# State-space mixer, routed experts, attention and an MLP over token tiles

A Trainium2 kernel in raw Bass, and a series of changes to it. Each change is traced through the code, then its result is given.

The kernel keeps a batch of tokens in SBUF as tiles of 128 rows and takes them through a mixer, a routed expert layer, attention and an MLP, with a normalisation after each. For the experts, Pool scatters token rows into `xd` by `idx`, SP streams them through `xin` and `ob`, and PE, Activation and DVE work on pairs of blocks in a software pipeline whose expert numbers PE reads from `tab`. Pool then gathers the results from `od` into slots, and DVE adds them weighted by `wk`. For attention, SP writes bf16 parts to DRAM, loads them back as stacks in `qst` and `kst`, and announces each head group through `stack_ready`. Every order between engines comes from explicit semaphores: compute adds 1 and each DMA adds 16.

## The inputs

The reference program's inputs, by name, type and shape:

~~~text
L0_attn_x: float32 [4, 512, 128]
L0_attn_A_log: float32 [1, 1, 64]
L0_attn_Dmat: float32 [64, 128]
L0_attn_W_in: float32 [256, 128]
L0_attn_b_in: float32 [256]
L0_attn_W_xp: float32 [64, 128]
L0_attn_b_xp: float32 [64]
L0_attn_W_out: float32 [128, 128]
L0_attn_b_out: float32 [128]
L0_attn_gamma: float32 [128]
L0_attn_beta: float32 [128]
L0_ffn_gate_w: float32 [64, 128]
L0_ffn_gate_bias: float32 [64]
L0_ffn_Wg: float32 [64, 88, 128]
L0_ffn_Wu: float32 [64, 88, 128]
L0_ffn_Wd: float32 [64, 128, 88]
L0_ffn_Sg: float32 [176, 128]
L0_ffn_Su: float32 [176, 128]
L0_ffn_Sd: float32 [128, 176]
L1_attn_Wq: float32 [128, 128]
L1_attn_bq: float32 [128]
L1_attn_Wk: float32 [128, 128]
L1_attn_bk: float32 [128]
L1_attn_Wv: float32 [128, 128]
L1_attn_bv: float32 [128]
L1_attn_Wo: float32 [128, 128]
L1_attn_bo: float32 [128]
L1_ffn_k0: bool [256, 512]
L1_ffn_k1: bool [512, 512]
L1_ffn_k2: bool [512, 128]
L1_ffn_s0: float32 []
L1_ffn_s1: float32 []
L1_ffn_s2: float32 []
~~~

## The kernel

This version passes the check below. Parts that the changes do not touch are left out, as marked.

~~~python
from contextlib import ExitStack
import concourse.bass as bass
from concourse import mybir
P = 128
ALU = mybir.AluOpType
ACT = mybir.ActivationFunctionType
F32 = mybir.dt.float32
BF16 = mybir.dt.bfloat16
U8 = mybir.dt.uint8
U32 = mybir.dt.uint32
I32 = mybir.dt.int32
AX_X = mybir.AxisListType.X
EPS = 1e-5
ROUTED_SCALE = 2.5
HEADS = 16
GROUPS = 8
GROUPS_KEPT = 4
TOP_K = 8
def build(nc, x, a_log, dmat, w_in, b_in, w_xp, b_xp, w_out, b_out, gamma, beta,
          gate_w, gate_bias, w_gu, w_d, w_sh, w_shd, w_qkv, b_qk, b_v, w_o, b_o, k0, k1, k2, s012, ident, out):
    B, L, M = x.shape
    T = B * L
    NT = T // P
    TB = L // P
    S = dmat.shape[0]
    E = gate_w.shape[1]
    EG = E // GROUPS
    I2 = w_gu.shape[2]
    I = I2 // 2
    KI = 96
    TILES = (NT * 3 // 8, NT - NT * 3 // 8)
    FIRST = (0, TILES[0])
    BODY = 16
    BLOCKS = [-(-(n * P * TOP_K + E * (P - 1)) // (P * BODY)) * BODY for n in TILES]
    BODIES = [n // BODY for n in BLOCKS]
    NB = sum(BLOCKS)
    NPAIR = NB // 2
    COLS = [-(-n // P) for n in BLOCKS]
    HT = NT // 2
    AHEAD = 8
    HD = M // HEADS
    HG = 4
    GB = HEADS // HG
    NGR = B * GB
    SCALE = float(M) ** -0.5
    TURN_IN, QK_IN, V_IN = {3: 2, 6: 3}, {4: 2, 7: 3}, {5: 2, 8: 3}
    HEAD_GROUPS = 10
    STACKS_AT = (0, 0, 6, 9)
    COMBINED = {-2: (6, 7), 0: (8, 9), 1: (10,), 2: (11,), 3: (12,), 4: (13,), 5: (14, 15)}
    NP = 3
    ND = NP * HD
    KD = NP * ND
    KS = KD + NP
    PARTS = (NP, 2 * NP - 1)
    F = k1.shape[0]
    FC = F // P
    with ExitStack() as ctx:
        def sb(name, shape, dt=F32):
            return ctx.enter_context(nc.sbuf_tensor(name, shape, dt))
        def sem(name):
            return ctx.enter_context(nc.semaphore(name))
        xt = sb("xt", [P, NT, M])
        xT = sb("xT", [P, T])
        tmp = sb("tmp", [P, NT, M])
# ... lines 65 to 130 left out
        SH = 2 * HEADS
# ... lines 132 to 137 left out
        gb = big[:, 2:4].rearrange("p a (s k m) -> p (a s) k m", k=TOP_K, m=M)
        gb2 = arena[:, 2 * half:2 * half + 3 * TOP_K * M].rearrange("p (s k m) -> p s k m", k=TOP_K, m=M)
        late_slot = big[:, 1, T - TOP_K * M:T].rearrange("p (k m) -> p k m", m=M)
        vt = big[:, 0].rearrange("p (i m c) -> p i m c", i=NGR, m=TB)
        ot = big[:, 1].rearrange("p (t m) -> p t m", t=NT)
        otg = big[:, 1].rearrange("p (b m g c) -> p b m g c", b=B, m=TB, g=GB)
        ering = big[:, 2:4].rearrange("p a (s n) -> p (a s) n", n=L)
        kf = arena[:, 2 * half:2 * half + 3 * TOP_K * M].bitcast(BF16)
        w0 = kf[:, 0:F]
        w1 = kf[:, F:F + FC * F].rearrange("p (c n) -> p c n", c=FC)
        w2 = kf[:, F + FC * F:F + FC * F + FC * M].rearrange("p (c n) -> p c n", c=FC)
        mlp = arena[:, 0:2 * half].bitcast(BF16)
        assert 3 * NP * T <= 2 * half * 2 and FC * L == T
        xp = mlp[:, 0:NP * T].rearrange("p (c n) -> p c n", c=NP)
        h1, h2 = (mlp[:, NP * T * a:NP * T * (a + 1)].rearrange("p (c k n) -> p c k n", c=NP, k=FC) for a in (1, 2))
        hid, rest = (big[:, a].rearrange("p (c n) -> p c n", c=FC) for a in (0, 2))
        qf, qr, oT = (t[:].rearrange("p t e -> p (t e)").rearrange("p (o n) -> p o n", o=2) for t in (sc, ra, ch))
        parts = places[:].rearrange("p a n -> p (a n)").rearrange("p (o c n) -> p o c n", o=2, c=NP)
        vs = keep[:].rearrange("p t e -> p (t e)").rearrange("p (k m h c) -> p k m h c", k=2, m=TB, h=HG)
        mx = sb("mx", [P, 2, HG * TB])
        mr = sb("mr", [P, 2, HG * TB])
        mp = sb("mp", [P, 2, P // (HG * TB), HG * TB], BF16)
        zeros = sb("zeros", [P, 4 * M])
        mT = sb("mT", [NP * HG * TB, 2, P], BF16)
        rc = sb("rc", [P, TB, HG])
        def banks_of(f):
            banks = -(-E * TILES[f] // 512)
            return [slice(E // banks * c, E // banks * (c + 1)) for c in range(banks)]
        def back_slot(t):
            n = t - FIRST[1]
            return (late_slot if n % 4 == 3 else gb2[:, n % 4]), g2_in[n % 4], 16 * TOP_K * (n // 4 + 1)
        ps = ctx.enter_context(nc.psum_tensor("ps", [P, 8, 512], F32))
        xd, od = ([nc.dram_tensor(f"{n}{f}", (BLOCKS[f] * P, M), F32, kind="Internal").ap() for f in range(2)] for n in ("xd", "od"))
        scr = [nc.dram_tensor(f"scr{o}", (B, PARTS[o], HD, HEADS, L), BF16, kind="Internal").ap() for o in range(2)]
        one_rows = nc.dram_tensor("one_rows", (NP, HEADS * L), BF16, kind="Internal").ap()
        s_idf = sem("s_idf")
        s_x = [sem(f"s_x{q}") for q in range(B)]
        s_w, s_we, s_wa = sem("s_w"), sem("s_we"), sem("s_wa")
        s_idb, s_const, s_decay = sem("s_idb"), sem("s_const"), sem("s_decay")
        s_st, s_rstd, s_v, s_p, s_xn = sem("s_st"), sem("s_rstd"), sem("s_v"), sem("s_p"), sem("s_xn")
        s_tr, s_trs = sem("s_tr"), sem("s_trs")
        s_xz, s_xzs, s_u, s_h = sem("s_xz"), sem("s_xzs"), sem("s_u"), sem("s_h")
        s_y, s_ys, s_yo, s_xb = sem("s_y"), sem("s_ys"), sem("s_yo"), sem("s_xb")
        s_lg, s_lgs = sem("s_lg"), sem("s_lgs")
        s_zero = [sem(f"s_zero{f}") for f in range(2)]
        s_zeros, s_cum, s_pos, s_idx, s_eid, s_tab = (sem(n) for n in ("s_zeros", "s_cum", "s_pos", "s_idx", "s_eid", "s_tab"))
        ld, stq, g_in = ([sem(f"{n}{r}") for r in range(4)] for n in ("ld", "stq", "g_in"))
        s_sc, g2_in = ([sem(f"{n}{r}") for r in range(k)] for n, k in (("s_sc", 2), ("g2_in", 4)))
        rows_back, comb, s_wk = sem("rows_back"), sem("comb"), sem("s_wk")
        xt_ready, x_copied, s_sh = sem("xt_ready"), sem("x_copied"), sem("s_sh")
        gu_ready, sg_ready, hm_ready = sem("gu_ready"), sem("sg_ready"), sem("hm_ready")
        th_ready, th_copied, d_ready, acc_done = sem("th_ready"), sem("th_copied"), sem("d_ready"), sem("acc_done")
        s_qk, s_qks, s_part = sem("s_qk"), sem("s_qks"), sem("s_part")
        s_pw = [sem(f"s_pw{o}") for o in range(2)]
        s_stk = [sem(f"s_stk{r}") for r in range(2 * GB)]
        s_ones, s_one_rows, s_vv, s_vvs = sem("s_ones"), sem("s_one_rows"), sem("s_vv"), sem("s_vvs")
        stack_ready = sem("stack_ready")
        s1_ready, s1_free, split_done = sem("s1_ready"), sem("s1_free"), sem("split_done")
        mT_ready, mT_copied, max_in = sem("mT_ready"), sem("mT_copied"), sem("max_in")
        s2_ready, exp_ready, pv_done = sem("s2_ready"), sem("exp_ready"), sem("pv_done")
        vs_ready, o_evac, o_turn, o_norm = sem("vs_ready"), sem("o_evac"), sem("o_turn"), sem("o_norm")
        rc_done, s_vs = sem("rc_done"), sem("s_vs")
        s_pr, s_kf, s_f, s_fs, s_out, s_r = sem("s_pr"), sem("s_kf"), sem("s_f"), sem("s_fs"), sem("s_out"), sem("s_r")
        s_fo, s_hid, s_rest, s_mid, s_xp = sem("s_fo"), sem("s_hid"), sem("s_rest"), sem("s_mid"), sem("s_xp")
        block = ctx.enter_context(nc.Block())
        tiled = "b (t p) m -> p (b t) m"
        def write_parts(sp, b):
            for o in range(2):
                sp.wait_ge(s_part, 2 * b + o + 1)
                for c in range(PARTS[o]):
                    sp.dma_start(scr[o][b, c].rearrange("d h n -> h d n"), parts[:, o, c % NP]).then_inc(s_pw[o], 16)
        def load_stack(sp, i):
            b, g = i // GB, i % GB
            hd = HG * (i % (2 * GB))
            for o, stack in enumerate((qst, kst)):
                sp.wait_ge(s_pw[o], 16 * PARTS[o] * (b + 1))
                for a in range(NP):
                    c = o * a
                    sp.dma_start(stack[ND * a:ND * a + ND, hd:hd + HG, :].rearrange("p h n -> p (h n)"),
                                 scr[o][b, c:c + NP, :, HG * g:HG * g + HG].rearrange("c d h n -> (c d) (h n)")).then_inc(s_stk[i % (2 * GB)], 16)
        def stacked(sp, i):
            sp.wait_ge(s_stk[i % (2 * GB)], 16 * 2 * NP * (i // (2 * GB) + 1))
            sp.sem_inc(stack_ready, 1)
        @block.sync
        def _(sp):
            sp.dma_start(idf[:], ident).then_inc(s_idf, 16)
            for q in range(B):
                sp.dma_start(xt[:, TB * q:TB * q + TB, :], x.rearrange(tiled, p=P)[:, TB * q:TB * q + TB, :]).then_inc(s_x[q], 16)
            for dst, src in ((w_in_s[:], w_in), (w_xp_s[:], w_xp), (dmat_s[0:S], dmat), (dmat_s[S:2 * S], dmat),
                             (w_out_s[:], w_out), (gamma_s[:], gamma), (beta_s[:], beta), (b_in_s[:], b_in),
                             (b_xp_s[0:S], b_xp), (b_xp_s[S:2 * S], b_xp), (decay[0:S], a_log), (decay[S:2 * S], a_log),
# ... lines 229 to 231 left out
            def clear_rows(f):
                sp.dma_start(xd[f].rearrange("(p b c) m -> p b (c m)", p=P, c=4),
                             zeros[:].unsqueeze(1).broadcast_to([P, BLOCKS[f] // 4, 4 * M])).then_inc(s_zero[f], 16)
# ... lines 235 to 248 left out
                sp.dma_start(dst, src).then_inc(s_wa, 16)
            sp.wait_ge(s_const, 1)
            sp.dma_start(one_rows.rearrange("c (p n) -> c p n", n=P // 2).rearrange("c p n -> (c p) n").rearrange("(p a) n -> p a n", p=P),
                         onesb[:, 0:P // 2].unsqueeze(1).broadcast_to([P, NP * HEADS * L // (P * (P // 2)), P // 2])).then_inc(s_one_rows, 16)
            for f in range(2):
                sp.wait_ge(s_eid, f + 1)
                for c in range(COLS[f]):
                    at, n = AHEAD + f * BLOCKS[0] + P * c, min(P, BLOCKS[f] - P * c)
                    sp.dma_start(tab[0:1, at:at + n], eid[0:n, f * COLS[0] + c:f * COLS[0] + c + 1]).then_inc(s_tab, 16)
            sp.wait_ge(s_sc[0], 16 * TILES[0] * TOP_K)
            xq, oq = ([a.rearrange("(q j p) m -> p q j m", j=4, p=P) for a in d] for d in (xd, od))
            QUADS = [n // 4 for n in BLOCKS]
            def quads(q, done, src, dst, store):
                for r in range(4):
                    if src is not None:
                        sp.wait_ge(xt_ready, done * 2 + (2 * r + 2))
                        sp.dma_start(xin[:, r], src[:, bass.ds(q + r, 1)].rearrange("p a j m -> p (a j) m")).then_inc(ld[r], 16)
                    sp.wait_ge(acc_done, done * 2 + (2 * r + 4))
                    sp.dma_start(dst[:, bass.ds(store + r, 1)].rearrange("p a j m -> p (a j) m"), ob[:, r]).then_inc(stq[r], 16)
            for r in range(4):
                sp.dma_start(xin[:, r], xq[0][:, r]).then_inc(ld[r], 16)
            with sp.Fori(0, BODIES[0] - 1) as j:
                q = sp.snap(j * 4)
                quads(q + 4, q, xq[0], oq[0], q)
            sp.wait_ge(s_sc[1], 16 * TILES[1] * TOP_K)
            quads(0, QUADS[0] - 4, xq[1], oq[0], QUADS[0] - 4)
            with sp.Fori(0, BODIES[1] - 1) as j:
                q = sp.snap(j * 4)
                quads(q + 4, q + QUADS[0], xq[1], oq[1], q)
            quads(0, QUADS[0] + QUADS[1] - 4, None, oq[1], QUADS[1] - 4)
            sp.wait_ge(d_ready, NT + NPAIR)
            sp.wait_ge(s_one_rows, 16)
            for b in range(2):
                sp.dma_start(qst[KD:KS, HEADS * b:HEADS * b + HEADS].rearrange("p h n -> p (h n)"), one_rows).then_inc(s_ones, 16)
            write_parts(sp, 0)
            for i in range(GB):
                load_stack(sp, i)
            sp.wait_ge(s_ones, 32)
            stacked(sp, 0)
            stacked(sp, 1)
            for i in range(NGR):
                sp.wait_ge(mT_copied, i + 1)
                hd = HG * (i % (2 * GB))
                sp.dma_start(kst[KD:KS, hd:hd + HG, :].rearrange("p h n -> p (h n)"), mT[:, i % 2, :]).then_inc(max_in, 16)
                sp.wait_ge(max_in, 16 * (i + 1))
                if i + 2 < NGR and i + 2 != 2 * GB:
                    stacked(sp, i + 2)
                for b in range(1, B):
                    if i == STACKS_AT[b]:
                        write_parts(sp, b)
                        for n in range(GB * b, GB * b + GB):
                            if n >= 2 * GB:
                                sp.wait_ge(s2_ready, HG * TB * (n - 2 * GB + 1))
                            load_stack(sp, n)
                            if n == 2 * GB:
                                stacked(sp, n)
            for q in range(B):
                sp.wait_ge(s_xn, 4 * B + q + 1)
                sp.dma_start(out.rearrange(tiled, p=P)[:, TB * q:TB * q + TB, :], xt[:, TB * q:TB * q + TB, :]).then_inc(s_out, 16)
            sp.wait_ge(s_out, 16 * B)
            sp.wait_ge(s_we, 16 * 6)
            sp.wait_ge(s_wa, 16 * 9)
        @block.gpsimd
        def _(pool):
            pn = [0]
            def own(ins):
                pn[0] += 1
                ins.then_inc(s_p, 1)
                pool.wait_ge(s_p, pn[0])
            def rstd_of(k):
                pool.wait_ge(s_st, k + 1)
                q = k % B
                r = rstd[:, TB * q:TB * q + TB]
                own(pool.tensor_scalar(r, mv[:, TB * q:TB * q + TB, 1], EPS, None, ALU.add))
                pool.tensor_tensor(r, r, minus_half[:], ALU.pow).then_inc(s_rstd, 1)
            own(pool.memset(minus_half[:], -0.5))
            own(pool.memset(zeros[:], 0.0))
            pool.sem_inc(s_zeros, 1)
            own(pool.memset(mp[:], 0.0))
            own(pool.memset(hm[:], 0.0))
            for q in range(B):
                rstd_of(q)
            own(pool.tensor_tensor(xb[:], xt[:], xt[:], ALU.add))
            pool.wait_ge(s_w, 16 * 15)
            pool.tensor_tensor(xb[:], xb[:], rows[:, 0:1].broadcast_to([P, NT, M]), ALU.add).then_inc(s_xb, 1)
# ... lines 334 to 343 left out
            own(pool.memset(ones_e[:], 1.0))
            own(pool.memset(tab[:], 0))
            own(pool.iota(thr[:], [[P, TILES[1]]], base=0, channel_multiplier=0, allow_small_or_imprecise_dtypes=True))
            own(pool.iota(bnum[:], [[P, 2]], base=0, channel_multiplier=1, allow_small_or_imprecise_dtypes=True))
            own(pool.memset(before[:], 1.0))
            own(pool.affine_select(out=before[:], in_=before[:], pattern=[[1, GROUPS], [-1, GROUPS]], compare_op=ALU.is_ge,
                                   fill=0.0, base=-1, channel_multiplier=0))
            pool.sem_inc(s_const, 1)
            for q in range(B, 2 * B):
                rstd_of(q)
            for f in range(2):
                pool.wait_ge(s_zero[f], 16)
                pool.wait_ge(s_idx, f + 1)
                pool.wait_ge(s_xn, B + 2 * f + 2)
                for t in range(FIRST[f], FIRST[f] + TILES[f]):
                    for k in range(TOP_K):
                        pool.indirect_dma_start(out=xd[f], out_offset=bass.IndirectOffsetOnAxis(ap=idx[:, t, k:k + 1], axis=0),
                                                in_=xt[:, t], in_offset=None).then_inc(s_sc[f], 16)
            own(pool.memset(vs, 0.0))
            own(pool.memset(vs[:, :, :, :, HD:HD + 1], 1.0))
            pool.sem_inc(s_vs, 1)
            def bring(f, t, slot, landed):
                for k in range(TOP_K):
                    pool.indirect_dma_start(out=slot[:, k], out_offset=None, in_=od[f],
                                            in_offset=bass.IndirectOffsetOnAxis(ap=idx[:, t, k:k + 1], axis=0)).then_inc(landed, 16)
            for r in range(4):
                pool.wait_ge(stq[r], 16 * BODIES[0])
            for t in range(TILES[0]):
                if t >= 4:
                    pool.wait_ge(comb, TOP_K * (t - 3))
                bring(0, t, gb[:, t % 4], g_in[t % 4])
                pool.wait_ge(g_in[t % 4], 16 * TOP_K * (t // 4 + 1))
                pool.sem_inc(rows_back, 1)
            rstd_of(2 * B)
            for r in range(4):
                pool.wait_ge(stq[r], 16 * sum(BODIES))
            for t in range(FIRST[1], NT):
                n = t - FIRST[1]
                if n == 3:
                    rstd_of(2 * B + 1)
                if n == 7:
                    rstd_of(2 * B + 2)
                if n >= 4:
                    last = [max(ts) for ts in COMBINED.values() if t - 4 in ts][0]
                    pool.wait_ge(comb, TOP_K * (last + 1))
                bring(1, t, *back_slot(t)[:2])
            def qk_parts(b):
                for o in range(2):
                    pool.wait_ge(s_qks, 2 * b + o + 1)
                    own(pool.tensor_tensor(qr[:, o], qf[:, o], parts[:, o, 0], ALU.subtract))
                    own(pool.tensor_copy(parts[:, o, 1], qr[:, o]))
                    pool.tensor_tensor(parts[:, o, 2], qr[:, o], parts[:, o, 1], ALU.subtract).then_inc(s_part, 1)
            rstd_of(2 * B + 3)
            pool.wait_ge(s_wa, 16 * 9)
            pool.wait_ge(comb, TOP_K * NT)
            lower = xbT[:].rearrange("p u a m -> p (u a m)")
            upper = hmT[:].rearrange("p u a m -> p (u a m)")
            own(pool.tensor_scalar(upper, kb[:, 0], 2.0, None, ALU.mult))
            own(pool.tensor_scalar(lower, kb[:, 1], 2.0, None, ALU.mult))
            own(pool.tensor_tensor(w0, upper, lower, ALU.subtract))
            own(pool.tensor_scalar(w1, kb1[:], 2.0, -1.0, ALU.mult, ALU.add))
            own(pool.tensor_scalar(w2, kb2[:], 2.0, -1.0, ALU.mult, ALU.add))
            pool.tensor_scalar(s_row[:, 0:2], s_row[:, 0:2], 2.0, None, ALU.mult).then_inc(s_kf, 1)
            qk_parts(3)
            pool.wait_ge(s_xn, 3 * B)
            pool.tensor_tensor(xb[:], xt[:], rows[:, 2:3].broadcast_to([P, NT, M]), ALU.add).then_inc(s_xb, 1)
            for q in range(3 * B, 5 * B):
                rstd_of(q)
        @block.scalar
        def _(act):
# ... lines 414 to 419 left out
            def turned(k, dst, **how):
                act.wait_ge(s_tr, k + 1)
                act.activation(dst, ps[:, k % B, :], ACT.Identity, **how).then_inc(s_trs, 1)
# ... lines 423 to 434 left out
            for t in range(NT + 2):
# ... lines 436 to 438 left out
                if 1 <= t <= NT:
                    act.wait_ge(th_ready, t)
                    act.activation(hmT[0:KI, (t - 1) % 2], ps[0:KI, 4 + (t - 1) % 2, 0:2 * P].rearrange("p (a i) -> p a i", a=2), ACT.Copy).then_inc(th_copied, 1)
            def act_pair(s, u, earlier=0):
                static = isinstance(s, int)
                if not static or 1 <= s <= NPAIR:
# ... lines 445 to 450 left out
                if not static or 3 <= s:
                    quad, part = (u - 3) // 2 % 4, (u - 3) % 2
                    if part == 0 and (not static or s >= 11):
                        act.wait_ge(stq[quad], 16 * ((s - 3) // 8) if static else earlier * 16 + (32 if u >= 3 else 16))
                    act.wait_ge(d_ready, s + (NT - 2))
                    act.activation(ob[:, quad, 2 * part:2 * part + 2], ps[:, 6 + (u - 3) % 2, 0:2 * M].rearrange("p (a m) -> p a m", a=2),
# ... lines 457 to 466 left out
            def turn_in(b, bank):
                act.wait_ge(s_tr, 2 * B + b + 1)
                act.activation(xT[:, L * b:L * b + L], ps[:, bank, :], ACT.Identity).then_inc(s_trs, 1)
            def qk_in(b, o, bank):
                act.wait_ge(s_qk, 2 * b + o + 1)
                if b >= 1:
                    act.wait_ge(s_part, 2 * (b - 1) + o + 1)
                    act.wait_ge(s_pw[o], 16 * PARTS[o] * b)
                act.activation(parts[:, o, 0], ps[:, bank, :], ACT.Identity, bias=b_qk_s[:, o:o + 1])
                act.activation(qf[:, o], ps[:, bank, :], ACT.Identity, bias=b_qk_s[:, o:o + 1]).then_inc(s_qks, 1)
# ... lines 477 to 481 left out
            def stage_values(i, k):
                act.activation(vs[:, k, :, :, 0:HD], vt[:, bass.ds(i, 1)].rearrange("p a m (h d) -> p (a m) h d", h=HG),
                               ACT.Copy).then_inc(vs_ready, 1)
            def exps(i, mt):
                for h in range(HG):
                    act.wait_ge(s2_ready, HG * TB * i + (HG * mt + h + 1))
                    if h == 0:
                        act.wait_ge(pv_done, TB * i + (mt + 1))
                    act.activation(ering[:, HG * (mt % 2) + h], ps[:, 4 + h % 2, :], ACT.Exp, scale=SCALE).then_inc(exp_ready, 1)
# ... lines 491 to 520 left out
            def mlp_input(b):
                act.wait_ge(s_tr, 4 * B + b + 1)
                act.activation(xp[:, 0, L * b:L * b + L], ps[:, 4 + b, :], ACT.Copy)
                act.activation(xT[:, L * b:L * b + L], ps[:, 4 + b, :], ACT.Copy).then_inc(s_trs, 1)
            def middle(n, dst, c):
                act.wait_ge(s_rest, n + 1)
                act.activation(dst[:, 1, c], rest[:, c], ACT.Copy).then_inc(s_mid, 1)
# ... lines 528 to 551 left out
        def _(v):
            vn = [0]
            def own(ins):
                vn[0] += 1
                ins.then_inc(s_v, 1)
                v.wait_ge(s_v, vn[0])
            def stats(src, q):
                for t in range(TB * q, TB * q + TB):
                    ins = v.bn_stats(st[:, t], src[:, t])
                own(ins)
                for t in range(TB * q, TB * q + TB):
                    ins = v.bn_aggr(mv[:, t], st[:, t])
                ins.then_inc(s_st, 1)
            def normalise(dst, src, k):
                q = k % B
                v.wait_ge(s_rstd, k + 1)
                v.wait_ge(s_st, k + 1)
                for t in range(TB * q, TB * q + TB):
                    ins = v.tensor_scalar(dst[:, t], src[:, t], mv[:, t, 0:1], rstd[:, t:t + 1], ALU.subtract, ALU.mult)
                ins.then_inc(s_xn, 1)
# ... lines 572 to 592 left out
            def add_mixer(q):
                v.wait_ge(s_yo, q + 1)
                own(v.tensor_tensor(tmp[:, TB * q:TB * q + TB], ps[:, q].rearrange("p (t m) -> p t m", m=M),
                                    xb[:, TB * q:TB * q + TB], ALU.add))
                stats(tmp, q)
# ... lines 598 to 604 left out
            def shared(t):
                if t < NT:
                    v.wait_ge(sg_ready, t + 1)
                    v.tensor_tensor(hm[:, t % 2, :, 0:I], sg[:, t % 2], ps[:, 2 + t % 2, I2:2 * I2].rearrange("p (a i) -> p a i", a=2),
                                    ALU.mult).then_inc(hm_ready, 1)
                if t >= 2:
                    v.wait_ge(d_ready, t - 1)
                    v.tensor_tensor(xb[:, t - 2], ps[:, 6 + t % 2, 0:M], xt[:, t - 2], ALU.add).then_inc(s_sh, 1)
            def route(f):
                def beside(*steps):
                    if f == 1:
                        for t in steps:
                            shared(t)
# ... lines 618 to 703 left out
                own(ins)
                v.tensor_scalar(idx[:, ts], dst[:, ts], -1.0, None, ALU.add).then_inc(s_idx, 1)
                if f == 0:
                    normalise(xt, tmp, B + 3)
# ... lines 708 to 721 left out
            def weights_of(t, step):
                ts = bass.ds(t, 1)
                if step == 0:
                    v.tensor_tensor(picked, ch[:, ts].broadcast_to([P, TOP_K, E]),
                                    dst[:, ts].rearrange("p t k -> p (t k)").unsqueeze(2).broadcast_to([P, TOP_K, E]), ALU.is_equal).then_inc(s_wk, 1)
                    return
                v.wait_ge(s_wk, t * 4 + step)
                if step == 1:
                    v.tensor_tensor(picked, picked, rb[:, ts].broadcast_to([P, TOP_K, E]), ALU.mult).then_inc(s_wk, 1)
                elif step == 2:
                    v.tensor_reduce(wsum[:], picked, AX_X, ALU.add).then_inc(s_wk, 1)
                else:
                    v.tensor_copy(wk[:, ts].rearrange("p t k -> p (t k)"), wsum[:]).then_inc(s_wk, 1)
            def dve_pair(s, u):
# ... lines 736 to 739 left out
                if not static or 1 <= s <= NPAIR:
                    v.wait_ge(sg_ready, s + NT)
                    v.tensor_tensor(hm[:, (u - 1) % 2, :, 0:I], sg[:, (u - 1) % 2],
                                    ps[:, 2 + (u - 1) % 2, 0:2 * I2].rearrange("p (a i) -> p a i", a=2)[:, :, I:I2], ALU.mult).then_inc(hm_ready, 1)
            def dve_body(t, s0, back=None):
                for u in range(8):
                    dve_pair(s0 + u, u)
                    if back is not None:
                        add_row(back, u)
                    if u % 2:
                        weights_of(t, u // 2)
            def add_row(t, k):
                if k >= 1:
                    v.wait_ge(comb, t * TOP_K + k)
                ts = bass.ds(t, 1)
                v.scalar_tensor_tensor(out=tmp[:, ts], in0=gb[:, bass.ds(t % 4, 1), k], scalar=wk[:, ts, k], in1=(tmp if k else xb)[:, ts],
                                       op0=ALU.mult, op1=ALU.add).then_inc(comb, 1)
            assert sum(BODIES) == NT
            for t in range(2):
                dve_body(t, 8 * t)
            with v.Fori(0, BODIES[0]) as j:
                dve_body(j + 2, v.snap(j * 8 + 16))
            with v.Fori(0, TILES[0]) as t:
                s0 = v.snap(t * 8 + (8 * BODIES[0] + 16))
                v.wait_ge(rows_back, t + 1)
                dve_body(t + (BODIES[0] + 2), s0, t)
            for t in range(BODIES[0] + 2 + TILES[0], NT):
                dve_body(t, 8 * t)
            stats(tmp, 0)
            dve_pair(NPAIR, 0)
            normalise(xt, tmp, 2 * B)
            def combine(tiles, k):
                for n, t in enumerate(tiles):
                    slot, landed, count = back_slot(t)
                    if k == 0:
                        v.wait_ge(landed, count)
                    else:
                        v.wait_ge(comb, TOP_K * tiles[0] + len(tiles) * (k - 1) + n + 1)
                    v.scalar_tensor_tensor(out=tmp[:, t], in0=slot[:, k], scalar=wk[:, t, k:k + 1],
                                           in1=(tmp if k else xb)[:, t], op0=ALU.mult, op1=ALU.add).then_inc(comb, 1)
                if k == TOP_K - 1:
                    v.wait_ge(comb, TOP_K * (tiles[-1] + 1))
            def qk_parts(b, o):
                v.wait_ge(s_qks, 2 * b + o + 1)
                own(v.tensor_tensor(qr[:, o], qf[:, o], parts[:, o, 0], ALU.subtract))
                own(v.tensor_copy(parts[:, o, 1], qr[:, o]))
                v.tensor_tensor(parts[:, o, 2], qr[:, o], parts[:, o, 1], ALU.subtract).then_inc(s_part, 1)
            def v_in(b, bank):
                v.wait_ge(s_vv, b + 1)
                v.tensor_tensor(vt[:, GB * b:GB * b + GB].rearrange("p g m c -> p m g c"),
                                ps[:, bank].rearrange("p (m g c) -> p m g c", m=TB, g=GB),
                                rows[:, 1:2].rearrange("p a (g c) -> p a g c", g=GB).broadcast_to([P, TB, GB, HG * HD]),
                                ALU.add).then_inc(s_vvs, 1)
            v.wait_ge(s_wa, 16 * 9)
# ... lines 794 to 796 left out
            for r in range(4):
                v.wait_ge(stq[r], 16 * sum(BODIES))
            def row_max(i, k, h, a):
                v.wait_ge(s1_ready, 2 * HG * i + (2 * h + a + 1))
                v.tensor_reduce(mx[:, k, TB * h + 2 * a:TB * h + 2 * a + 2], ps[:, 2 * a:2 * a + 2, :], AX_X,
                                ALU.max).then_inc(s1_free, 1)
            def copy_max(i, k):
                v.wait_ge(mT_ready, i + 1)
                if not (isinstance(i, int) and i < 2):
                    v.wait_ge(max_in, 16 * i - 16)
                v.tensor_copy(mT[:, k], ps[0:NP * HG * TB, 7, 0:P // 2].bitcast(BF16)).then_inc(mT_copied, 1)
            def norm_out(i, k, step):
                turnedv = ps[:, 7].rearrange("p (m h c) -> p m h c", m=TB, h=HG)
# ... lines 810 to 890 left out
            def add_x(q):
                v.wait_ge(s_pr, q + 1)
                own(v.tensor_tensor(tmp[:, TB * q:TB * q + TB], ps[:, 4 + q].rearrange("p (t m) -> p t m", m=M),
                                    xb[:, TB * q:TB * q + TB], ALU.add))
                stats(tmp, q)
            def mlp_input(q):
                v.wait_ge(s_trs, 4 * B + q + 1)
                cols = slice(L * q, L * q + L)
                own(v.tensor_tensor(qr[:, q % 2], xT[:, cols], xp[:, 0, cols], ALU.subtract))
                own(v.tensor_copy(xp[:, 1, cols], qr[:, q % 2]))
                v.tensor_tensor(xp[:, 2, cols], qr[:, q % 2], xp[:, 1, cols], ALU.subtract).then_inc(s_xp, 1)
            def last_part(n, dst, c):
                v.wait_ge(s_mid, n + 1)
                v.tensor_tensor(dst[:, 2, c], rest[:, c], dst[:, 1, c], ALU.subtract).then_inc(s_fs, 1)
# ... lines 905 to 913 left out
            def add_mlp(q):
                v.wait_ge(s_fo, q + 1)
                made = ps[:, 4:4 + TB, 0:M] if q == B - 1 else ps[:, 4 + q].rearrange("p (t m) -> p t m", m=M)
                own(v.scalar_tensor_tensor(out=tmp[:, TB * q:TB * q + TB], in0=made,
                                           scalar=s_row[:, 2:3], in1=xt[:, TB * q:TB * q + TB], op0=ALU.mult, op1=ALU.add))
                stats(tmp, q)
# ... lines 920 to 942 left out
        def _(pe):
            pe.wait_ge(s_idf, 16)
            def turn(k, src):
                if k >= B:
                    pe.wait_ge(s_trs, k - B + 1)
                for t in range(TB):
                    ins = pe.transpose(ps[:, k % B, P * t:P * t + P], src(TB * (k % B) + t), idf[:])
                ins.then_inc(s_tr, 1)
# ... lines 951 to 954 left out
            def to_xz(b, o):
                pe.matmul(ps[:, 4 + b, :], w_in_s[:, M * o:M * o + M], xT[:, L * b:L * b + L], start=True, stop=True).then_inc(s_xz, 1)
# ... lines 957 to 996 left out
            for f in range(2):
                for b in range(2 * f, 2 * f + 2):
                    pe.wait_ge(s_xn, B + b + 1)
                    turn(B + b, lambda t: xt[:, t])
                for t in range(HT):
                    if t % TB == 0:
# ... lines 1003 to 1007 left out
                    shared_expert()
                pe.wait_ge(s_const, 1)
                pe.wait_ge(s_cum, f + 1)
                for c, es in enumerate(banks_of(f)):
                    cols = slice(es.start * TILES[f], es.stop * TILES[f])
                    bank = ps[:, 4 + f + c, 0:cols.stop - cols.start]
                    pe.matmul(bank, tri[:], selb[f].rearrange("p e t -> p (e t)")[:, cols], start=True, stop=False)
                    pe.matmul(bank, onesb[:], exb[f].rearrange("p e t -> p (e t)")[:, cols], start=False, stop=True)
                pe.matmul(ps[:, 6 + f, 0:E], onesb[:], incb[f][:, :, TILES[f] - 1], start=True, stop=True).then_inc(s_pos, 1)
            def pe_pair(s, u, expert):
                static = isinstance(s, int)
                if not static or s < NPAIR:
                    quad, part = u // 2, u % 2
                    if part == 0:
                        pe.wait_ge(ld[quad], 16 * (s // 8) + 16 if static else s // 8 * 16 + 16)
                    for a in range(2):
                        ins = pe.transpose(ps[:, u % 2, P * a:P * a + P], xin[:, quad, 2 * part + a], idf[:])
                    ins.then_inc(xt_ready, 1)
                if not static or 1 <= s <= NPAIR:
                    pe.wait_ge(x_copied, s)
                    for a in range(2):
                        ins = pe.matmul(ps[:, 2 + (u - 1) % 2, I2 * a:I2 * a + I2], xbT[:, (u - 1) % 2, a],
                                        wgu_s[:, bass.ds(expert(2 * (u - 1) + a), 1), :].rearrange("p a n -> p (a n)"), start=True, stop=True)
                    ins.then_inc(gu_ready, 1)
                if not static or 2 <= s <= NPAIR + 1:
                    pe.wait_ge(hm_ready, s + (NT - 1))
                    for a in range(2):
                        ins = pe.transpose(ps[0:KI, 4 + u % 2, P * a:P * a + P], hm[:, u % 2, a], idf[:])
                    ins.then_inc(th_ready, 1)
                if not static or 3 <= s:
                    pe.wait_ge(th_copied, s + (NT - 2))
                    pe.wait_ge(acc_done, s - 2)
                    for a in range(2):
                        ins = pe.matmul(ps[:, 6 + (u - 3) % 2, M * a:M * a + M], hmT[0:KI, (u - 3) % 2, a],
                                        wd_s[0:KI, bass.ds(expert(2 * (u - 3) + a), 1), :].rearrange("p a n -> p (a n)"), start=True, stop=True)
                    ins.then_inc(d_ready, 1)
            def experts_of(first, blocks):
                _, got = nc.values_load_multi_w_load_instructions(
                    tab[0:1, bass.ds(first + (AHEAD + blocks[0]), len(blocks))], engines=[mybir.EngineType.PE],
                    min_val=0, max_val=E - 1, skip_runtime_bounds_check_because="the table holds minima with E - 1")
                return lambda b: got[b - blocks[0]]
            pe.wait_ge(s_tab, 16 * sum(COLS))
            pe.wait_ge(s_idx, 2)
            chosen = experts_of(0, range(-6, 14))
            for u in range(8):
                pe_pair(u, u, chosen)
            with pe.Fori(1, NB // BODY) as j:
                chosen = experts_of(j * BODY, range(-6, 14))
                s0 = pe.snap(j * 8)
                for u in range(8):
                    pe_pair(s0 + u, u, chosen)
            chosen = experts_of(NB, range(-6, 0))
            for u in range(3):
                pe_pair(NPAIR + u, u, chosen)
            pe.wait_ge(s_wa, 16 * 9)
            pe.wait_ge(s_idb, 1)
            def turn_in(b, bank):
                pe.wait_ge(s_xn, 2 * B + b + 1)
                for t in range(TB):
                    ins = pe.transpose(ps[:, bank, P * t:P * t + P], xt[:, TB * b + t], idf[:])
                ins.then_inc(s_tr, 1)
            def q_or_k(b, o, bank):
                pe.wait_ge(s_trs, 2 * B + b + 1)
                if b >= 1:
                    pe.wait_ge(s_qks, 2 * b + (o if bank == 7 else 0))
                pe.matmul(ps[:, bank, :], w_qkv_s[:, M * o:M * o + M], xT[:, L * b:L * b + L], start=True, stop=True).then_inc(s_qk, 1)
            def v_in(b, bank):
                if b >= 1:
                    pe.wait_ge(s_vvs, b)
                for t in range(TB):
                    ins = pe.matmul(ps[:, bank, P * t:P * t + P], xT[:, L * b + P * t:L * b + P * t + P], w_qkv_s[:, 2 * M:3 * M],
                                    start=True, stop=True)
                ins.then_inc(s_vv, 1)
            def qkv_in(b):
                for o in range(2):
                    q_or_k(b, o, 4 + o)
                v_in(b, 6)
            turn_in(0, 0)
            qkv_in(0)
            def head(i, h):
                if isinstance(i, int):
                    return slice(HG * (i % (2 * GB)) + h, HG * (i % (2 * GB)) + h + 1)
                return bass.ds(i % (2 * GB) * HG + h, 1)
            def flat(ap):
                return ap.rearrange("p a n -> p (a n)")
            def max_scores(i, h, c):
                if c % 2 == 0:
                    pe.wait_ge(s1_free, 2 * HG * i + (2 * h + c // 2 + 1))
                ins = pe.matmul(ps[:, c, :], flat(kst[0:KD, head(i, h), P * c:P * c + P]), flat(qst[0:KD, head(i, h), :]),
                                start=True, stop=True)
                if c % 2:
                    ins.then_inc(s1_ready, 1)
            def scores(i, mt, h):
                if mt == 0 and h == 0:
                    pe.wait_ge(max_in, 16 * i + 16)
                pe.wait_ge(exp_ready, HG * TB * i + (HG * mt + h + 1))
                pe.matmul(ps[:, 4 + h % 2, :], flat(qst[0:KS, head(i, h), P * mt:P * mt + P]), flat(kst[0:KS, head(i, h), :]),
                          start=True, stop=True).then_inc(s2_ready, 1)
            def values(i, k, mt):
                if mt == 0:
                    pe.wait_ge(vs_ready, i + 1)
                    if not isinstance(i, int) or i >= 1:
                        pe.wait_ge(o_evac, i)
                pe.wait_ge(exp_ready, HG * TB * i + (HG * (mt + 1) + 2))
                for h in range(HG):
                    ins = pe.matmul(ps[32 * h:32 * h + 32, 6, :], vs[:, k, mt, h], ering[:, HG * (mt % 2) + h],
                                    start=(mt == 0), stop=(mt == TB - 1))
                ins.then_inc(pv_done, 1)
            def turn_max(i, k):
                pe.wait_ge(split_done, i + 1)
                if not isinstance(i, int) or i >= 3:
                    pe.wait_ge(o_norm, i - 2)
                pe.transpose(ps[:, 7, 0:P // 2].bitcast(BF16), mp[:, k].rearrange("p c n -> p (c n)"), idb[:]).then_inc(mT_ready, 1)
# ... lines 1121 to 1164 left out
            def bank_back(i):
                if i in TURN_IN:
                    pe.wait_ge(s_trs, 2 * B + TURN_IN[i] + 1)
                if i in QK_IN:
                    pe.wait_ge(s_qks, 2 * QK_IN[i] + 2)
                if i in V_IN:
                    pe.wait_ge(s_vvs, V_IN[i] + 1)
# ... lines 1172 to 1199 left out
            def out_in(b):
                pe.wait_ge(o_norm, GB * (b + 1))
                turn(3 * B + b, lambda t: ot[:, t])
            def project(b):
                pe.wait_ge(s_trs, 3 * B + b + 1)
                for t in range(TB):
                    ins = pe.matmul(ps[:, 4 + b, P * t:P * t + P], xT[:, L * b + P * t:L * b + P * t + P], w_o_s[:], start=True, stop=True)
                ins.then_inc(s_pr, 1)
# ... lines 1208 to 1213 left out
            def mlp_input(b):
                pe.wait_ge(s_xn, 3 * B + b + 1)
                for t in range(TB):
                    ins = pe.transpose(ps[:, 4 + b, P * t:P * t + P], xt[:, TB * b + t], idf[:])
                ins.then_inc(s_tr, 1)
# ... lines 1219 to 1264 left out
def kernel(**inputs):
# ... lines 1266 to 1290 left out
    args = {k: nc.dram_tensor(k, v.shape, mb.dt.from_np(v.dtype), kind="ExternalInput").ap() for k, v in arrays.items()}
    out = nc.dram_tensor("out", a["L0_attn_x"].shape, mb.dt.float32, kind="ExternalOutput").ap()
# ... lines 1293 to 1295 left out
~~~

## The check

Each version is built for the chip and then run in the instruction-level simulator with its race detector on. The run must end, and the outputs must be finite and agree with the reference within bounds. A version can fail by a data race (a PSUM bank conflict among them), a semaphore race, a deadlock, NaN or inf, wrong values, a read of memory that it has not written, or a refusal by the build. The simulator fills memory that was never written with NaN and refuses most reads of bytes that still belong to an earlier tile.

## Change 1, to the kernel above

This one passes the check and is taken as given; a later change starts from it.

~~~diff
--- before.py
+++ after.py
@@ -38,6 +38,7 @@
     COLS = [-(-n // P) for n in BLOCKS]
     HT = NT // 2
     AHEAD = 8
+    FLYING = 4
     HD = M // HEADS
     HG = 4
     GB = HEADS // HG
@@ -165,7 +166,7 @@
             return [slice(E // banks * c, E // banks * (c + 1)) for c in range(banks)]
         def back_slot(t):
             n = t - FIRST[1]
-            return (late_slot if n % 4 == 3 else gb2[:, n % 4]), g2_in[n % 4], 16 * TOP_K * (n // 4 + 1)
+            return late_slot if n % 4 == 3 else gb2[:, n % 4]
         ps = ctx.enter_context(nc.psum_tensor("ps", [P, 8, 512], F32))
         xd, od = ([nc.dram_tensor(f"{n}{f}", (BLOCKS[f] * P, M), F32, kind="Internal").ap() for f in range(2)] for n in ("xd", "od"))
         scr = [nc.dram_tensor(f"scr{o}", (B, PARTS[o], HD, HEADS, L), BF16, kind="Internal").ap() for o in range(2)]
@@ -181,8 +182,9 @@
         s_lg, s_lgs = sem("s_lg"), sem("s_lgs")
         s_zero = [sem(f"s_zero{f}") for f in range(2)]
         s_zeros, s_cum, s_pos, s_idx, s_eid, s_tab = (sem(n) for n in ("s_zeros", "s_cum", "s_pos", "s_idx", "s_eid", "s_tab"))
-        ld, stq, g_in = ([sem(f"{n}{r}") for r in range(4)] for n in ("ld", "stq", "g_in"))
-        s_sc, g2_in = ([sem(f"{n}{r}") for r in range(k)] for n, k in (("s_sc", 2), ("g2_in", 4)))
+        ld, stq = ([sem(f"{n}{r}") for r in range(4)] for n in ("ld", "stq"))
+        s_sc = [[sem(f"s_sc{f}{r}") for r in range(FLYING)] for f in range(2)]
+        g_in = [sem(f"g_in{r}") for r in range(FLYING)]
         rows_back, comb, s_wk = sem("rows_back"), sem("comb"), sem("s_wk")
         xt_ready, x_copied, s_sh = sem("xt_ready"), sem("x_copied"), sem("s_sh")
         gu_ready, sg_ready, hm_ready = sem("gu_ready"), sem("sg_ready"), sem("hm_ready")
@@ -255,7 +257,8 @@
                 for c in range(COLS[f]):
                     at, n = AHEAD + f * BLOCKS[0] + P * c, min(P, BLOCKS[f] - P * c)
                     sp.dma_start(tab[0:1, at:at + n], eid[0:n, f * COLS[0] + c:f * COLS[0] + c + 1]).then_inc(s_tab, 16)
-            sp.wait_ge(s_sc[0], 16 * TILES[0] * TOP_K)
+            for r in range(FLYING):
+                sp.wait_ge(s_sc[0][r], 16 * (TILES[0] * TOP_K // FLYING))
             xq, oq = ([a.rearrange("(q j p) m -> p q j m", j=4, p=P) for a in d] for d in (xd, od))
             QUADS = [n // 4 for n in BLOCKS]
             def quads(q, done, src, dst, store):
@@ -270,7 +273,8 @@
             with sp.Fori(0, BODIES[0] - 1) as j:
                 q = sp.snap(j * 4)
                 quads(q + 4, q, xq[0], oq[0], q)
-            sp.wait_ge(s_sc[1], 16 * TILES[1] * TOP_K)
+            for r in range(FLYING):
+                sp.wait_ge(s_sc[1][r], 16 * (TILES[1] * TOP_K // FLYING))
             quads(0, QUADS[0] - 4, xq[1], oq[0], QUADS[0] - 4)
             with sp.Fori(0, BODIES[1] - 1) as j:
                 q = sp.snap(j * 4)
@@ -357,23 +361,34 @@
                 pool.wait_ge(s_xn, B + 2 * f + 2)
                 for t in range(FIRST[f], FIRST[f] + TILES[f]):
                     for k in range(TOP_K):
+                        n = TOP_K * (t - FIRST[f]) + k
+                        if n >= FLYING:
+                            pool.wait_ge(s_sc[f][n % FLYING], 16 * (n // FLYING))
                         pool.indirect_dma_start(out=xd[f], out_offset=bass.IndirectOffsetOnAxis(ap=idx[:, t, k:k + 1], axis=0),
-                                                in_=xt[:, t], in_offset=None).then_inc(s_sc[f], 16)
+                                                in_=xt[:, t], in_offset=None).then_inc(s_sc[f][n % FLYING], 16)
             own(pool.memset(vs, 0.0))
             own(pool.memset(vs[:, :, :, :, HD:HD + 1], 1.0))
             pool.sem_inc(s_vs, 1)
-            def bring(f, t, slot, landed):
+            def bring(f, t, slot):
                 for k in range(TOP_K):
+                    n = TOP_K * t + k
+                    if n >= FLYING:
+                        pool.wait_ge(g_in[n % FLYING], 16 * (n // FLYING))
+                    if k == FLYING - 1 and t != FIRST[f]:
+                        pool.sem_inc(rows_back, 1)
                     pool.indirect_dma_start(out=slot[:, k], out_offset=None, in_=od[f],
-                                            in_offset=bass.IndirectOffsetOnAxis(ap=idx[:, t, k:k + 1], axis=0)).then_inc(landed, 16)
+                                            in_offset=bass.IndirectOffsetOnAxis(ap=idx[:, t, k:k + 1], axis=0)).then_inc(g_in[n % FLYING], 16)
+            def last_landed(f):
+                for r in range(FLYING):
+                    pool.wait_ge(g_in[r], 16 * ((FIRST[f] + TILES[f]) * TOP_K // FLYING))
+                pool.sem_inc(rows_back, 1)
             for r in range(4):
                 pool.wait_ge(stq[r], 16 * BODIES[0])
             for t in range(TILES[0]):
                 if t >= 4:
                     pool.wait_ge(comb, TOP_K * (t - 3))
-                bring(0, t, gb[:, t % 4], g_in[t % 4])
-                pool.wait_ge(g_in[t % 4], 16 * TOP_K * (t // 4 + 1))
-                pool.sem_inc(rows_back, 1)
+                bring(0, t, gb[:, t % 4])
+            last_landed(0)
             rstd_of(2 * B)
             for r in range(4):
                 pool.wait_ge(stq[r], 16 * sum(BODIES))
@@ -386,7 +401,8 @@
                 if n >= 4:
                     last = [max(ts) for ts in COMBINED.values() if t - 4 in ts][0]
                     pool.wait_ge(comb, TOP_K * (last + 1))
-                bring(1, t, *back_slot(t)[:2])
+                bring(1, t, back_slot(t))
+            last_landed(1)
             def qk_parts(b):
                 for o in range(2):
                     pool.wait_ge(s_qks, 2 * b + o + 1)
@@ -770,9 +786,9 @@
             normalise(xt, tmp, 2 * B)
             def combine(tiles, k):
                 for n, t in enumerate(tiles):
-                    slot, landed, count = back_slot(t)
+                    slot = back_slot(t)
                     if k == 0:
-                        v.wait_ge(landed, count)
+                        v.wait_ge(rows_back, t + 1)
                     else:
                         v.wait_ge(comb, TOP_K * tiles[0] + len(tiles) * (k - 1) + n + 1)
                     v.scalar_tensor_tensor(out=tmp[:, t], in0=slot[:, k], scalar=wk[:, t, k:k + 1],
@@ -1014,7 +1030,7 @@
                     pe.matmul(bank, tri[:], selb[f].rearrange("p e t -> p (e t)")[:, cols], start=True, stop=False)
                     pe.matmul(bank, onesb[:], exb[f].rearrange("p e t -> p (e t)")[:, cols], start=False, stop=True)
                 pe.matmul(ps[:, 6 + f, 0:E], onesb[:], incb[f][:, :, TILES[f] - 1], start=True, stop=True).then_inc(s_pos, 1)
-            def pe_pair(s, u, expert):
+            def pe_pair(s, u, expert, load=None):
                 static = isinstance(s, int)
                 if not static or s < NPAIR:
                     quad, part = u // 2, u % 2
~~~

## Change 2, to the kernel above

~~~diff
--- before.py
+++ after.py
@@ -1014,7 +1014,7 @@
                     pe.matmul(bank, tri[:], selb[f].rearrange("p e t -> p (e t)")[:, cols], start=True, stop=False)
                     pe.matmul(bank, onesb[:], exb[f].rearrange("p e t -> p (e t)")[:, cols], start=False, stop=True)
                 pe.matmul(ps[:, 6 + f, 0:E], onesb[:], incb[f][:, :, TILES[f] - 1], start=True, stop=True).then_inc(s_pos, 1)
-            def pe_pair(s, u, expert):
+            def pe_pair(s, u, expert, load=None):
                 static = isinstance(s, int)
                 if not static or s < NPAIR:
                     quad, part = u // 2, u % 2
@@ -1029,6 +1029,8 @@
                         ins = pe.matmul(ps[:, 2 + (u - 1) % 2, I2 * a:I2 * a + I2], xbT[:, (u - 1) % 2, a],
                                         wgu_s[:, bass.ds(expert(2 * (u - 1) + a), 1), :].rearrange("p a n -> p (a n)"), start=True, stop=True)
                     ins.then_inc(gu_ready, 1)
+                if load is not None:
+                    load()
                 if not static or 2 <= s <= NPAIR + 1:
                     pe.wait_ge(hm_ready, s + (NT - 1))
                     for a in range(2):
@@ -1041,24 +1043,24 @@
                         ins = pe.matmul(ps[:, 6 + (u - 3) % 2, M * a:M * a + M], hmT[0:KI, (u - 3) % 2, a],
                                         wd_s[0:KI, bass.ds(expert(2 * (u - 3) + a), 1), :].rearrange("p a n -> p (a n)"), start=True, stop=True)
                     ins.then_inc(d_ready, 1)
-            def experts_of(first, blocks):
-                _, got = nc.values_load_multi_w_load_instructions(
-                    tab[0:1, bass.ds(first + (AHEAD + blocks[0]), len(blocks))], engines=[mybir.EngineType.PE],
-                    min_val=0, max_val=E - 1, skip_runtime_bounds_check_because="the table holds minima with E - 1")
-                return lambda b: got[b - blocks[0]]
+            def pe_pairs(first, s0, pairs):
+                ids = {}
+                def load_ids(quad, quads=1):
+                    _, got = nc.values_load_multi_w_load_instructions(
+                        tab[0:1, bass.ds(first + (AHEAD + 4 * quad), 4 * quads)], engines=[mybir.EngineType.PE],
+                        min_val=0, max_val=E - 1, skip_runtime_bounds_check_because="the table holds minima with E - 1")
+                    for n in range(4 * quads):
+                        ids[4 * quad + n] = got[n]
+                load_ids(-2, 2)
+                for u in range(pairs):
+                    later = pairs == 8 and u % 2 == 0
+                    pe_pair(s0 + u, u, lambda b: ids[b], (lambda: load_ids(u // 2)) if later else None)
             pe.wait_ge(s_tab, 16 * sum(COLS))
             pe.wait_ge(s_idx, 2)
-            chosen = experts_of(0, range(-6, 14))
-            for u in range(8):
-                pe_pair(u, u, chosen)
+            pe_pairs(0, 0, 8)
             with pe.Fori(1, NB // BODY) as j:
-                chosen = experts_of(j * BODY, range(-6, 14))
-                s0 = pe.snap(j * 8)
-                for u in range(8):
-                    pe_pair(s0 + u, u, chosen)
-            chosen = experts_of(NB, range(-6, 0))
-            for u in range(3):
-                pe_pair(NPAIR + u, u, chosen)
+                pe_pairs(j * BODY, pe.snap(j * 8), 8)
+            pe_pairs(NB, NPAIR, 3)
             pe.wait_ge(s_wa, 16 * 9)
             pe.wait_ge(s_idb, 1)
             def turn_in(b, bank):
~~~

The change replaces `experts_of` by `pe_pairs`, which loads eight expert ids before the pairs and four more inside every second `pe_pair` of a body of eight, after the gate matmuls. Two things are to be checked: whether `ids` holds each block's entry by the time `expert` asks for it, and whether each slice of `tab` that `load_ids` reads starts at the entry of the block it is stored under.

`load_ids(-2, 2)` fills keys -8 to -1 before the first pair. In a body of eight, `load()` runs at `u` 0, 2, 4 and 6 and fills keys 2u to 2u + 3. The gate matmuls of step `u` ask for 2u - 2 and 2u - 1: -2 and -1 at step 0, 0 and 1 at step 1, up to 12 and 13 at step 7, which step 6 loaded. The down matmuls ask for 2u - 6 and 2u - 5, four keys older. With `pairs` 3, the one gate step asks for -2 and -1 and the down steps for -6 to -1. Every key is present when asked for.

SP writes block b's id at entry `AHEAD` + b. `load_ids` reads from `first + (AHEAD + 4 * quad)`, the entry of block first + 4 * quad, and stores it under 4 * quad. `NB` is 256, so the last body has `first` 240 and ends at block 255. At `first` 0 the negative keys hold the zeros of `pool.memset(tab[:], 0)`, and the static tests on `s` keep them from any matmul. PE waits for `16 * sum(COLS)` before the first read.

Verdict: it passes the check.

Result: the version passed the check.

## Change 3, to the kernel above

~~~diff
--- before.py
+++ after.py
@@ -300,8 +300,8 @@
                             if n >= 2 * GB:
                                 sp.wait_ge(s2_ready, HG * TB * (n - 2 * GB + 1))
                             load_stack(sp, n)
-                            if n == 2 * GB:
-                                stacked(sp, n)
+                if i + 2 < NGR:
+                    stacked(sp, i + 2)
             for q in range(B):
                 sp.wait_ge(s_xn, 4 * B + q + 1)
                 sp.dma_start(out.rearrange(tiled, p=P)[:, TB * q:TB * q + TB, :], xt[:, TB * q:TB * q + TB, :]).then_inc(s_out, 16)
~~~

The change removes the `stacked(sp, n)` call for group `2 * GB` and adds a `stacked(sp, i + 2)` call after the loop over `b`. Two things are to be checked: whether `stack_ready` counts each group once, so that its value implies the stacks up to that group have landed, and whether group `2 * GB` is announced only after its `load_stack` calls.

Each call of `stacked` adds 1 to `stack_ready`. The two calls before the loop make 2, for groups 0 and 1. The call under `if i + 2 < NGR and i + 2 != 2 * GB:` is still there, so pass 0 makes 3 and 4 for group 2, and pass 1 makes 5 and 6 for group 3. In `max_scores` PE has no wait on `s_stk` before it reads `kst` and `qst`, and in the kernel above group 4 takes the count to 5, so 5 has to mean that groups 0 to 4 have landed. Yet group 4's loads, issued in pass 0 on `s_stk[4]`, are waited for (count 96) only in pass 2.

Group 3's count of 4 is early too, but it follows the waits on `s_pw` for `write_parts(sp, 1)`. Those 16-engine transfers were issued after group 3's loads, and by the Trainium skill's DMA page an increment lands after that engine's earlier writes. Group 4 has no such cover: the one later transfer that SP waits for before the count is 5, pass 1's on `max_in`, writes `NP` = 3 partitions and so runs on at most three engines.

Group `2 * GB` is 8. Pass 6 skips the guarded call, loads groups 8 to 11, then waits for 192 on `s_stk[0]`, so that place holds. PE's first score matmul of group 4 reads `qst` while its stack may still be arriving.

Verdict: it fails with a data race.

Result: the version failed with a data race.

~~~text
RaceCondition: Single-core race (core 0)
READ(arena) without proper synchronization with prior op WRITE(arena) that updates s_stk4 to 16, but this READ only waited on s_stk4 >= 0. The prior op is SDMA packets on HWDGE queue of SP (qSPDynamicHW) engines 0,1,2,3,4,5,6,7,8,9,10,11 (#212 on engine 0).
Prior Instruction I-362 :  SP DMACopy wait:S[s_pw0]>=96 out=[dt.bfloat16@arena_set+8192:[[38912, 24], [1, 2048]]] in=[dt.bfloat16@scr0_set+196608:[[8192, 24], [1, 2048]]] queue=qSPDynamicHW mode=Copy oob_is_err=True cce_op=AluOpType.bypass single_packet=False ant_dge_precooked=True  update:S[s_stk4]+=16
[cut]
~~~

## Change 4, on top of change 1

~~~diff
--- before.py
+++ after.py
@@ -1045,6 +1045,8 @@
                         ins = pe.matmul(ps[:, 2 + (u - 1) % 2, I2 * a:I2 * a + I2], xbT[:, (u - 1) % 2, a],
                                         wgu_s[:, bass.ds(expert(2 * (u - 1) + a), 1), :].rearrange("p a n -> p (a n)"), start=True, stop=True)
                     ins.then_inc(gu_ready, 1)
+                if load is not None:
+                    load()
                 if not static or 2 <= s <= NPAIR + 1:
                     pe.wait_ge(hm_ready, s + (NT - 1))
                     for a in range(2):
@@ -1057,24 +1059,24 @@
                         ins = pe.matmul(ps[:, 6 + (u - 3) % 2, M * a:M * a + M], hmT[0:KI, (u - 3) % 2, a],
                                         wd_s[0:KI, bass.ds(expert(2 * (u - 3) + a), 1), :].rearrange("p a n -> p (a n)"), start=True, stop=True)
                     ins.then_inc(d_ready, 1)
-            def experts_of(first, blocks):
-                _, got = nc.values_load_multi_w_load_instructions(
-                    tab[0:1, bass.ds(first + (AHEAD + blocks[0]), len(blocks))], engines=[mybir.EngineType.PE],
-                    min_val=0, max_val=E - 1, skip_runtime_bounds_check_because="the table holds minima with E - 1")
-                return lambda b: got[b - blocks[0]]
+            def pe_pairs(first, s0, pairs):
+                ids = {}
+                def load_ids(quad, quads=1):
+                    _, got = nc.values_load_multi_w_load_instructions(
+                        tab[0:1, bass.ds(first + (AHEAD + 4 * quad), 4 * quads)], engines=[mybir.EngineType.PE],
+                        min_val=0, max_val=E - 1, skip_runtime_bounds_check_because="the table holds minima with E - 1")
+                    for n in range(4 * quads):
+                        ids[4 * quad + n] = got[n]
+                load_ids(-2, 2)
+                for u in range(pairs):
+                    later = pairs == 8 and u % 2 == 0
+                    pe_pair(s0 + u, u, lambda b: ids[b], (lambda: load_ids(u // 2)) if later else None)
             pe.wait_ge(s_tab, 16 * sum(COLS))
             pe.wait_ge(s_idx, 2)
-            chosen = experts_of(0, range(-6, 14))
-            for u in range(8):
-                pe_pair(u, u, chosen)
+            pe_pairs(0, 0, 8)
             with pe.Fori(1, NB // BODY) as j:
-                chosen = experts_of(j * BODY, range(-6, 14))
-                s0 = pe.snap(j * 8)
-                for u in range(8):
-                    pe_pair(s0 + u, u, chosen)
-            chosen = experts_of(NB, range(-6, 0))
-            for u in range(3):
-                pe_pair(NPAIR + u, u, chosen)
+                pe_pairs(j * BODY, pe.snap(j * 8), 8)
+            pe_pairs(NB, NPAIR, 3)
             pe.wait_ge(s_wa, 16 * 9)
             pe.wait_ge(s_idb, 1)
             def turn_in(b, bank):
~~~

The change replaces `experts_of` by `pe_pairs`, whose `load_ids` fetches expert ids four blocks at a time through the `load` argument of `pe_pair`, after an initial eight. Two things are to be checked: whether the down matmuls' `expert(2 * (u - 3) + a)` finds ids of the right blocks at each body's start, and whether each gate matmul's ids are loaded in an earlier step.

Step `u` of the down matmuls asks for keys 2u - 6 and 2u - 5, so steps 0 to 2 of a body need -6 to -1. `load_ids(-2, 2)`, issued before step 0, reads eight entries from `first + (AHEAD - 8)`, that is from entry `first`. SP writes block b at entry `AHEAD` + b, so these are blocks first - 8 to first - 1, stored as -8 to -1. `first` is `j * BODY`, 16 per body, and `s0` is `j * 8`, two blocks to a pair; pair s0 - 3 owns blocks first - 6 and first - 5. In the first body `3 <= s` keeps those steps out, and the closing call at `NB` = 256 finds blocks 250 to 255.

The gate matmuls ask for 2u - 2 and 2u - 1. The load inside an even step `u` follows its gate and fills 2u to 2u + 3. Step 0 uses the initial load; steps 1 and 2 use step 0's, steps 3 and 4 use step 2's, steps 5 and 6 use step 4's, step 7 uses step 6's. PE runs each load before the matmuls of the next step, and `tab` is complete from the wait on `16 * sum(COLS)`.

Verdict: it passes the check.

Result: the version passed the check.

## Change 5, on top of change 2

~~~diff
--- before.py
+++ after.py
@@ -38,6 +38,7 @@
     COLS = [-(-n // P) for n in BLOCKS]
     HT = NT // 2
     AHEAD = 8
+    IN_FLIGHT = 3
     HD = M // HEADS
     HG = 4
     GB = HEADS // HG
@@ -357,13 +358,18 @@
                 pool.wait_ge(s_xn, B + 2 * f + 2)
                 for t in range(FIRST[f], FIRST[f] + TILES[f]):
                     for k in range(TOP_K):
+                        ahead = (t - FIRST[f]) * TOP_K + k - IN_FLIGHT
+                        if ahead >= 0:
+                            pool.wait_ge(s_sc[f], 16 * (ahead + 1))
                         pool.indirect_dma_start(out=xd[f], out_offset=bass.IndirectOffsetOnAxis(ap=idx[:, t, k:k + 1], axis=0),
                                                 in_=xt[:, t], in_offset=None).then_inc(s_sc[f], 16)
             own(pool.memset(vs, 0.0))
             own(pool.memset(vs[:, :, :, :, HD:HD + 1], 1.0))
             pool.sem_inc(s_vs, 1)
-            def bring(f, t, slot, landed):
+            def bring(f, t, slot, landed, earlier):
                 for k in range(TOP_K):
+                    if k >= IN_FLIGHT:
+                        pool.wait_ge(landed, 16 * (earlier + k - IN_FLIGHT + 1))
                     pool.indirect_dma_start(out=slot[:, k], out_offset=None, in_=od[f],
                                             in_offset=bass.IndirectOffsetOnAxis(ap=idx[:, t, k:k + 1], axis=0)).then_inc(landed, 16)
             for r in range(4):
@@ -371,7 +377,7 @@
             for t in range(TILES[0]):
                 if t >= 4:
                     pool.wait_ge(comb, TOP_K * (t - 3))
-                bring(0, t, gb[:, t % 4], g_in[t % 4])
+                bring(0, t, gb[:, t % 4], g_in[t % 4], t // 4 * TOP_K)
                 pool.wait_ge(g_in[t % 4], 16 * TOP_K * (t // 4 + 1))
                 pool.sem_inc(rows_back, 1)
             rstd_of(2 * B)
@@ -386,7 +392,7 @@
                 if n >= 4:
                     last = [max(ts) for ts in COMBINED.values() if t - 4 in ts][0]
                     pool.wait_ge(comb, TOP_K * (last + 1))
-                bring(1, t, *back_slot(t)[:2])
+                bring(1, t, *back_slot(t)[:2], n // 4 * TOP_K)
             def qk_parts(b):
                 for o in range(2):
                     pool.wait_ge(s_qks, 2 * b + o + 1)
~~~

The change makes the pool queue wait, before each scatter beyond the first `IN_FLIGHT` of a half and each gather beyond the first `IN_FLIGHT` of a tile, for the count of the transfer issued `IN_FLIGHT` places earlier. Two things are to be checked: whether a wait on `s_sc[f]` for `16 * (ahead + 1)` can be met only by the transfers it names, and whether the same is true of `landed` with `earlier` in `bring`.

All scatters of the first half add 16 each to the one semaphore `s_sc[0]`. With `IN_FLIGHT` 3, scatters 0, 1 and 2 go out without a wait. At `k` 3 of tile 0 `ahead` is 0, and Pool waits for 16 while three transfers that can supply 48 are outstanding. The DMA page of the Trainium skill says that a transfer's engines post their increments independently, and that two transfers in flight on one semaphore can fill each other's count. The 16 can come from scatter 0 alone or from parts of all three, scatter 2 included. The wait does not name its transfer, which is a semaphore race.

`bring` repeats the fault. `earlier` counts gathers of older tiles that have landed, but at `k` 3 of tile 0 the wait for 16 on `g_in[0]` faces three outstanding gathers. Pool issues all scatters before any gather, so `s_sc[0]` is met first.

On a chip no data would be harmed. These waits only pace issue, SP still waits for the full 768 on `s_sc[0]`, and each tile's readers still need all eight gathers.

Verdict: it fails with a semaphore race.

Result: the version failed with a semaphore race.

~~~text
SemaphoreRace: Pool (I-661) waits for semaphore $148 s_sc0 >= 16, which can be met by Pool (I-652) (incremented it to 16) and also by Pool (I-658) (incremented it to 48): on hardware the wait may pass after either.
~~~
